# A change to a kernel

A Trainium2 kernel in raw Bass. Each change is traced through the code before it is run; then its result is given, and at the end why.

## The inputs

From the reference program:

~~~python
kernel_name = 'mk_vit_tower_d1_tok_img1024_r4_b16b6e'
~~~

The reference program's inputs, by name, type and shape:

~~~text
x: float32 [32, 3, 224, 224]
L0_tok_W: float32 [256, 588]
L0_tok_b: float32 [256]
L0_attn_wq: float32 [256, 256]
L0_attn_wk: float32 [256, 64]
L0_attn_wv: float32 [256, 64]
L0_attn_wo: float32 [256, 256]
L0_ffn_clip_x: float32 [1]
L0_ffn_clip_down: float32 [1]
L0_ffn_w_gate: float32 [704, 256]
L0_ffn_w_up: float32 [704, 256]
L0_ffn_w_down: float32 [256, 704]
~~~

## The kernel

This version passes the check below. Parts that the changes do not touch are left out, as marked.

~~~python
from contextlib import ExitStack
import numpy as np
import concourse.bass as bass
from concourse import mybir
F32 = mybir.dt.float32
BF16 = mybir.dt.bfloat16
FP16 = mybir.dt.float16
INT8 = mybir.dt.int8
ALU = mybir.AluOpType
ACT = mybir.ActivationFunctionType
AX = mybir.AxisListType
P = 128
IMAGES, CHANNELS, PATCH, GRID = 32, 3, 14, 16
TOKENS = GRID * GRID
TB = TOKENS // P
D = 256
DC = D // P
# ... lines 18 to 20 left out
HEADS, KV, HD = 16, 4, 16
GROUPS = HEADS // KV
QK = HEADS + KV
QKV_COLS = (HEADS + 2 * KV) * HD
I = 704
IM = -(-I // P)
IH = I - (IM - 1) * P
EPS = 1e-5
QMAX = 127.0
# ... lines 30 to 35 stand in the diff
PAIRS_U = 6
PAIRS_S = HEADS // 2
UNIT_TILES = [(0, 0), (1, 0), (1, 1)]
GT = 512
# ... lines 40 to 42 left out
A_COLS = (IM - 1) * GT + GT // 2
# ... lines 44 to 48 left out
        self.known = isinstance(pair, int)
        self.n = 2 * pair + offset
        self.parity = offset % 2
        self.half = pair + offset // 2
# ... lines 53 to 66 left out
        step(x)
def wait(eng, sem, value):
# ... lines 69 to 78 stand in the diff
            return ctx.enter_context(nc.semaphore(name))
        def sb(name, shape, dt):
            return ctx.enter_context(nc.sbuf_tensor(name, shape, dt))
        act_all = sb("act_all", [P, NG * A_COLS], F32)
        wg_t = sb("wg_t", [P, DC, I], BF16)[:, :, :]
        wu_t = sb("wu_t", [P, DC, I], BF16)[:, :, :]
        wd_t = sb("wd_t", [P, IM, D], BF16)
        w_scale = sb("w_scale", [P, 2 * IM + DC], F32)
        down_row = sb("down_row", [P, D], F32)
# ... lines 88 to 92 left out
        eye_b = sb("eye_b", [P, P], BF16)
        ffn = sb("ffn", [P, 5120], F32)
# ... lines 95 to 97 left out
        def part(cols, dt=F32, rows=P):
            words = cols if dt == F32 else cols // 2
            view = act_all[0:rows, at[0]:at[0] + words]
            at[0] += words
            assert at[0] <= H_AT
            return view if dt == F32 else view.bitcast(dt)
# ... lines 104 to 113 left out
        h_t = part(2 * DC * TOKENS, FP16).rearrange("p (s b c t) -> p s b c t", s=2, b=TB, c=DC)
        qkv = part(TB * QKV_COLS).rearrange("p (b e) -> p b e", b=TB)
        rot_a = part(TB * QK * HD).rearrange("p (b h d) -> p b h d", b=TB, h=QK)
        rot_b = part(TB * QK * HD).rearrange("p (b h d) -> p b h d", b=TB, h=QK)
# ... lines 118 to 134 stand in the diff
        tri_f = part(P)
        tri_b = part(P, BF16)
        row_max = part(TB * HEADS).rearrange("p (b h) -> p b h", b=TB)
        row_max1 = part(2 * HEADS).rearrange("p (b h) -> p b h", b=2)
# ... lines 139 to 168 left out
        pair = [ctx.enter_context(nc.psum_tensor(f"pair{k}", [P, 1024], F32)) for k in range(4)]
        bank = [pair[k // 2][:, 512 * (k % 2):512 * (k % 2 + 1)] for k in range(8)]
        shared = bank[0:2]
        st_bank = bank[2:4]
        max_bank = bank[4:6]
        o_bank = bank[6:8]
# ... lines 175 to 180 left out
        weights_quantised = sem("weights_quantised")
        weights_turned = sem("weights_turned")
        weights_ready = sem("weights_ready")
# ... lines 184 to 186 left out
        x_high_ready = sem("x_high_ready")
        x_low_ready = sem("x_low_ready")
# ... lines 189 to 194 stand in the diff
        h_high_ready = sem("h_high_ready")
        h_low_ready = sem("h_low_ready")
# ... lines 197 to 201 left out
        rot_b_ready = sem("rot_b_ready")
        qk_ready = sem("qk_ready")
# ... lines 204 to 210 stand in the diff
        max_ready = sem("max_ready")
        scored = sem("scored")
        exp_done = sem("exp_done")
        masked = sem("masked")
        pv_done = sem("pv_done")
        o_copied = sem("o_copied")
# ... lines 217 to 251 left out
        def fence(eng):
            eng.sem_inc(waits_passed, 1)
        def h_of(img, tb=None):
# ... lines 255 to 259 left out
        def _(sp):
# ... lines 261 to 283 left out
            def next_x(n):
                sp.wait_ge(x_high_ready, n - 1)
                sp.wait_ge(x_low_ready, n - 1)
                load_x(n % 2, n)
            def turn_h(n):
                sp.wait_ge(h_low_ready, n + 1)
                if n > 0:
# ... lines 291 to 304 stand in the diff
                if g == 0:
                    sp.wait_ge(xq_first_ready, 1)
                else:
                    sp.wait_ge(xq_ready, g)
# ... lines 309 to 340 left out
        def _(pe):
            def take_bank(x, job):
                at = JOBS.index(job)
                back = 2
                while True:
                    turn, place = divmod(at - back, len(JOBS))
                    kind, nth = JOBS[place]
                    img = x + (ROLE[kind] + turn)
                    if img.exists():
                        wait(pe, read[kind], img.n * PER_IMAGE[kind] + (nth + 1))
                        break
                    back += 2
                    if turn < -3:
                        break
                return shared[at % 2]
            def patch(x, tb):
# ... lines 357 to 366 left out
                for c in range(KC):
                    k = P if c < KC - 1 else K_LAST
                    for sx, sw in PARTS:
                        mm = pe.matmul(b, xs[0:k, sx, c, tb * P:(tb + 1) * P], we[0:k, sw, c, :],
# ... lines 371 to 374 left out
            def project(x, tb):
# ... lines 376 to 380 left out
                for c in range(DC):
                    for sx, sw in PARTS:
                        mm = pe.matmul(b[:, 0:QKV_COLS], h_t[:, sx, tb, c, :], wqkv[:, sw, c, :],
# ... lines 384 to 467 stand in the diff
                w = x + -1
                b = take_bank(x, ("o_t", tb))
                if tb == 0:
                    pe.wait_ge(o_copied, w.n * 2 + 2)
# ... lines 472 to 503 stand in the diff
                            rows = P if m < IM - 1 else IH
                            mm = pe.transpose(bank[2 + 2 * k + c][:, m * 64:m * 64 + rows // 2].bitcast(BF16),
                                              (gate_q, up_q)[k][0:rows, m, c * P:(c + 1) * P],
                                              eye_b[0:rows, 0:rows])
                else:
                    for m in range(IM):
                        for c in range(DC):
                            at_ = ((m % 4) * DC + c) * 64
                            b = bank[6 + m // 4]
                            if m < IM - 1:
                                pe.transpose(b[:, at_:at_ + 64].bitcast(BF16), down_q[:, c, m * P:(m + 1) * P],
                                             eye_b[:, :])
                            else:
                                for half in range(2):
                                    pe.transpose(b[IH * half:IH * half + IH, at_:at_ + 64].bitcast(BF16),
                                                 down_q[:, c, m * P:I], eye_b[:, :])
                    for c in range(DC):
                        mm = pe.matmul(bank[7][:, D + c * P:D + (c + 1) * P], ones, down_diag[:, c, :],
                                       start=True, stop=True, skip_group_check=True)
                mm.then_inc(weights_turned, 1)
            def centre_weights():
                pe.wait_ge(consts_ready, 1)
                for c in range(DC):
                    mm = pe.matmul(bank[2][:, 0:QKV_COLS], ones, raw_wqkv[:, c, :], start=(c == 0),
                                   stop=(c == DC - 1))
                mm.then_inc(centre_done, 1)
            centre_weights()
            def step(x):
                z, y, w = (x + 2).exists(), (x + 1).exists(), (x + -1).exists()
                X = x.exists()
# ... lines 534 to 601 stand in the diff
                          start=True, stop=True, skip_group_check=True).then_inc(peak_spread, 1)
            pe.wait_ge(scales, 1)
# ... lines 604 to 662 left out
        def _(act):
# ... lines 664 to 678 left out
            def projected(x, tb):
                z = x + 2
                act.wait_ge(done["qkv"], z.n * 2 + (tb + 1))
                if tb == 0:
                    act.wait_ge(rstd_ready, z.n + 1)
                    wait(act, rot_a_ready, z.n)
                    wait(act, rot_b_ready, z.n)
                    wait(act, v_ready, z.n)
                act.activation(qkv[:, tb, :], shared[JOBS.index(("qkv", tb)) % 2][:, 0:QKV_COLS],
                               ACT.Copy, scale=rstd[:, tb:tb + 1]).then_inc(read["qkv"], 1)
# ... lines 689 to 750 stand in the diff
            act.activation(x_parts[0][:, 0], xt[0], ACT.Copy).then_inc(x_high_ready, 1)
            act.wait_ge(consts_loaded, CONSTS)
            act.wait_ge(centred, 1)
            act.activation(wqkv[:, 0], raw_wqkv, ACT.Copy, scale=W_UNIT).then_inc(weights_high, 1)
            act.activation(wo[:, 0], raw_wo, ACT.Copy, scale=W_UNIT).then_inc(weights_high, 1)
            act.activation(small[:, 2:4], small[:, 0:2], ACT.Exp, scale=-1.0).then_inc(sig_ready, 1)
            act.wait_ge(consts_ready, 1)
# ... lines 758 to 786 stand in the diff
                    projected(x, 0)
# ... lines 788 to 808 stand in the diff
            def copy_up(g, m):
                j = POOL_M.index(m)
                act.wait_ge(up_done, g * IM + (m + 1))
                wait(act, act_by_pool, g * len(POOL_M) + (j - 1))
                act.activation(up_sb[j], bank[5 + m % 3][:, :], ACT.Copy, scale=gate_scale[:, IM + m:IM + m + 1]
                               ).then_inc(up_copied, 1)
            def pass_b(half, k):
                g = 2 * half + k
                for m in range(IM):
                    cols = GT if m < IM - 1 else GT // 2
# ... lines 819 to 849 left out
        def _(pool):
# ... lines 851 to 857 stand in the diff
                z = x + 2
                pool.wait_ge(read["qkv"], z.n * 2 + 2)
                wait(pool, qk_ready, z.n)
                pool.tensor_tensor(rot_a, qk_of_qkv, rope_s[:, 0].to_broadcast([P, TB, QK, HD]),
                                   ALU.mult).then_inc(rot_a_ready, 1)
            def rotate_cross(x):
# ... lines 864 to 866 left out
                for half in range(2):
                    to = slice(8 * half, 8 * half + 8)
                    of = slice(8 - 8 * half, 16 - 8 * half)
                    op = pool.tensor_tensor(rot_b[:, :, :, to], qk_of_qkv[:, :, :, of],
                                            rope_s[:, 1, :, :, to].to_broadcast([P, TB, QK, 8]), ALU.mult)
                op.then_inc(rot_b_ready, 1)
            def flat(t):
# ... lines 874 to 882 stand in the diff
            def x_low(v):
                pool.wait_ge(x_high_ready, v.n + 1)
                pool.tensor_tensor(x_parts[v.parity][:, 1], xt[v.parity], x_parts[v.parity][:, 0],
                                   ALU.subtract).then_inc(x_low_ready, 1)
# ... lines 887 to 892 left out
            def step(x):
                v, z, w = (x + 3).exists(), (x + 2).exists(), (x + -1).exists()
                X = x.exists()
# ... lines 896 to 955 left out
        def _(dve):
            steps = [0]
            def link(op):
                steps[0] += 1
                op.then_inc(prep, 1)
                dve.wait_ge(prep, steps[0])
            def weights_low(nth, parts, raw_):
                dve.wait_ge(weights_high, nth)
                flat_ = "p c e -> p (c e)"
                dve.scalar_tensor_tensor(parts[:, 1].rearrange(flat_), raw_.rearrange(flat_), W_UNIT,
                                         parts[:, 0].rearrange(flat_), ALU.mult, ALU.subtract).then_inc(
                                             weights_split, 1)
# ... lines 968 to 975 stand in the diff
            weights_low(1, we, raw_we)
            dve.wait_ge(x_high_ready, 1)
            dve.tensor_tensor(x_parts[0][:, 1], xt[0], x_parts[0][:, 0], ALU.subtract).then_inc(x_low_ready, 1)
# ... lines 979 to 995 left out
            def quantise_weights(k):
                natural, q, tiles = FFN[k]
                dve.wait_ge(ffn_loaded, FFN_WEIGHTS)
                of = slice(IM * k, IM * k + tiles)
                link(dve.tensor_reduce(w_scale[:, of], natural, AX.X, ALU.max, apply_absolute_value=True))
                link(dve.tensor_scalar(w_scale[:, of], w_scale[:, of], 1.0 / QMAX, None, ALU.mult))
                link(dve.reciprocal(w_inv[:, of], w_scale[:, of]))
                for m in range(tiles):
                    op = dve.tensor_scalar(natural[:, m, :], natural[:, m, :], w_inv[:, IM * k + m:IM * k + m + 1],
# ... lines 1005 to 1035 stand in the diff
                first = 2 * (p % 2)
                dve.wait_ge(unit_scored, y.n * PAIRS_U + (p + 1))
                dve.tensor_reduce(to.rearrange("p (g k) -> p k g", g=GROUPS)[:, first:first + 2, :],
                                  pair[2][:, :].rearrange("p (k g t) -> p k g t", k=2, g=GROUPS), AX.X,
                                  ALU.max).then_inc(unit_reduced, 1)
            def merge_maxima(x):
                y = x + 1
                dve.wait_ge(unit_reduced, y.n * PAIRS_U + PAIRS_U)
                dve.tensor_tensor(row_max[:, 1, :], row_max1[:, 0, :], row_max1[:, 1, :], ALU.max).then_inc(
                    max_merged, 1)
# ... lines 1046 to 1057 stand in the diff
                fence(dve)
                for tb in range(TB):
# ... lines 1060 to 1072 left out
            def o_sums(x, tb):
                w = x + -1
                dve.wait_ge(done["o_t"], w.n * 2 + (tb + 1))
                o = shared[JOBS.index(("o_t", tb)) % 2][:, :].rearrange("p (h d) -> p h d", h=HEADS)
                dve.reciprocal(sums[:, tb], o[:, :, HD:HD + 1]).then_inc(sums_ready, 1)
            def o_normalise(x, tb):
                w = x + -1
# ... lines 1080 to 1086 stand in the diff
            def residual(x):
                w = x + -1
                wait(dve, h1_stored[w.parity], w.half * 16)
                dve.wait_ge(done["out"], w.n + 1)
                fence(dve)
                dve.scalar_tensor_tensor(h1[w.parity].rearrange("p b e -> p (b e)"),
                                         shared[JOBS.index(("out", 0)) % 2][:, :], 1.0 / W_UNIT, h_of(w),
                                         ALU.mult, ALU.add).then_inc(read["out"], 1)
# ... lines 1095 to 1102 stand in the diff
                fence(dve)
                for tb in range(TB):
                    dve.bn_stats(stats2[:, tb, :], h1[w.parity][:, tb, :]).then_inc(stats2_done, 1)
# ... lines 1106 to 1122 left out
            def peak_of(x):
                w = x + -1
                dve.wait_ge(xn2_ready, w.n * 2 + 2)
                fence(dve)
                dve.tensor_reduce(peak[:, bass.ds(w.n, 1)], h_of(w), AX.X, ALU.max,
# ... lines 1128 to 1161 stand in the diff
                if y:
                    reduce_pair(x, 5)
                    merge_maxima(x)
                    maxima_to_stack(x)
                if w:
                    norm2_stats(x)
                    norm2_moments(x)
# ... lines 1169 to 1179 stand in the diff
            dve.wait_ge(peak_spread, 1)
            link(dve.tensor_reduce(small[:, 5:6], bank[1][:, 0:P], AX.X, ALU.max))
            link(dve.tensor_scalar(small[:, 6:7], small[:, 5:6], small[:, 10:11], None, ALU.mult))
            link(dve.reciprocal(small[:, 7:8], small[:, 6:7]))
            dve.engine_nop().then_inc(x_inverse_ready, 1)
            dve.tensor_scalar(x8[0], h_all[:, 0:GTT * D], small[:, 7:8], QMAX, ALU.mult, ALU.min).then_inc(
# ... lines 1186 to 1195 stand in the diff
                dve.wait_ge(silu_ready, g * IM + (m + 1))
                dve.scalar_tensor_tensor(act_all[:, bass.ds(g * A_COLS + m * GT, cols)],
                                         bank[5 + m % 3][:, 0:cols], gate_scale[:, IM + m:IM + m + 1],
                                         silu[m % 3][:, 0:cols], ALU.mult, ALU.mult).then_inc(act_ready, 1)
            def act_peak_of(g, part_):
                first, last = ((0, 3), (3, IM))[part_]
                cols = min(last * GT, A_COLS) - first * GT
# ... lines 1203 to 1283 left out
    half = HD // 2
# ... lines 1285 to 1304 left out
~~~

## The check

Each version is built for the chip and then run in the instruction-level simulator with its race detector on. The run must end, and the outputs must be finite and agree with the reference within bounds. A version can fail by a data race, a semaphore race, a deadlock, NaN or inf, wrong values, a read of memory that it has not written, or a refusal by the build. The simulator fills memory that was never written with NaN and refuses most reads of bytes that still belong to an earlier tile.

## Change 1, to the kernel above

~~~diff
--- before.py
+++ after.py
@@ -30,6 +30,7 @@
 PARTS = ((0, 0), (0, 1), (1, 0))
 ROUND = 1.5 * 2.0 ** 23
 MASKED = -1e30
+FAR = 60000.0
 W_UNIT = 64.0
 M_UNIT = 64.0
 SCALE = HD ** -0.5
@@ -69,10 +70,9 @@
     if isinstance(value, int) and value <= 0:
         return
     eng.wait_ge(sem, value)
-JOBS = [("patch", 0), ("max_t", 0), ("max_t", 1), ("o_t", 0), ("o_t", 1),
-        ("stack_t", 0), ("qkv", 0), ("qkv", 1), ("on_t", 0), ("out", 0)]
-ROLE = {"patch": 2, "qkv": 2, "max_t": 1, "stack_t": 1, "o_t": -1, "on_t": -1, "out": -1}
-PER_IMAGE = {"patch": 1, "qkv": 2, "max_t": 2, "stack_t": 3, "o_t": 2, "on_t": 1, "out": 1}
+JOBS = [("patch", 0), ("o_t", 0), ("o_t", 1), ("qkv", 0), ("qkv", 1), ("out", 0)]
+ROLE = {"patch": 2, "qkv": 2, "o_t": -1, "out": -1}
+PER_IMAGE = {"patch": 1, "qkv": 2, "o_t": 2, "out": 1}
 def vit_layer(nc, x_t, w_emb, w_qkv, w_o, w_gate, w_up, w_down, clips, rope, eye, tri, out):
     with ExitStack() as ctx:
         def sem(name):
@@ -118,17 +118,17 @@
         qk = part(TB * QK * HD).rearrange("p (b h d) -> p b h d", b=TB, h=QK)
         qk_of_qkv = qkv[:, :, 0:QK * HD].rearrange("p b (h d) -> p b h d", h=QK)
         rope_s = part(2 * TB * HD).rearrange("p (s b h d) -> p s b h d", s=2, b=TB, h=1)
-        stack = part(TB * QK * 64, FP16).rearrange("p (b h k) -> p b h k", b=TB, h=QK)
+        stacks = [part(TB * QK * 64, FP16).rearrange("p (b h k) -> p b h k", b=TB, h=QK) for _ in range(2)]
         max_stack = part(TB * QK * 32, FP16).rearrange("p (b h k) -> p b h k", b=TB, h=QK)
-        max_op = part(5 * TOKENS, FP16).rearrange("p (g t) -> p g t", g=5)
-        q_op = [part(8 * TOKENS, FP16).rearrange("p (g t) -> p g t", g=8) for _ in range(2)]
-        k_op = [part(2 * TOKENS, FP16).rearrange("p (g t) -> p g t", g=2) for _ in range(2)]
+        max_op = part(5 * TOKENS, FP16).rearrange("p (b g t) -> p b g t", b=TB, g=5)
+        qk_op = [part(10 * TOKENS, FP16).rearrange("p (g t) -> p g t", g=10) for _ in range(2)]
         v_aug = [part(TB * KV * 32).rearrange("p (b h d) -> p b h d", b=TB, h=KV) for _ in range(2)]
-        probs = part(8 * 4 * P).rearrange("p (h k s) -> p h k s", h=8, k=4)
-        diagonals = probs.rearrange("p h (a b) s -> p (h a) b s", a=2)[:, :, 0, :]
+        probs = [t.rearrange("p (h k s) -> p h k s", h=8, k=4) for t in (part(8 * 4 * P), ffn[:, 0:8 * 4 * P])]
+        diagonals = [p.rearrange("p h (a b) s -> p (h a) b s", a=2)[:, :, 0, :] for p in probs]
         o_sb = part(GROUPS * TOKENS).rearrange("p (g t) -> p g t", g=GROUPS)
         on = part(TB * D).rearrange("p (b e) -> p b e", b=TB)
-        on_t = part(2 * DC * TOKENS, FP16).rearrange("p (s c t) -> p s c t", s=2, c=DC)
+        on_parts = ffn[:, 4096:4608].bitcast(FP16).rearrange("p (s e) -> p s e", s=2)
+        on_t = part(2 * DC * TOKENS, FP16).rearrange("p (s b c t) -> p s b c t", s=2, b=TB, c=DC)
         h1 = [part(TB * D).rearrange("p (b e) -> p b e", b=TB) for _ in range(2)]
         eye_f = part(P)
         eye_h = part(P, FP16)
@@ -189,6 +189,11 @@
         on_high_ready = sem("on_high_ready")
         done = {k: sem(f"{k}_done") for k in ROLE}
         read = {k: sem(f"{k}_read") for k in ROLE}
+        max_turned = [sem("max_turned0"), sem("max_turned1")]
+        first_turned = [sem("first_turned0"), sem("first_turned1")]
+        second_turned = [sem("second_turned0"), sem("second_turned1")]
+        on_low_ready = sem("on_low_ready")
+        on_turned = [sem("on_turned0"), sem("on_turned1")]
         stats_done = sem("stats_done")
         var_ready = sem("var_ready")
         rstd_ready = sem("rstd_ready")
@@ -204,7 +209,6 @@
         high_ready = sem("high_ready")
         low_ready = sem("low_ready")
         stack_copied = sem("stack_copied")
-        stack_high = sem("stack_high")
         unit_scored = sem("unit_scored")
         unit_reduced = sem("unit_reduced")
         max_merged = sem("max_merged")
@@ -291,14 +295,44 @@
                     sp.wait_ge(done["qkv"], n * 2)
                 sp.dma_start_transpose(h_t.rearrange("p s b c t -> p (s b c) t"),
                                        h_parts.rearrange("p s e -> p (s e)")).then_inc(h_turned[n % 2], 16)
+            def turn_max(n):
+                sp.wait_ge(high_ready, n + 1)
+                if n > 0:
+                    sp.wait_ge(unit_scored, n * PAIRS_U)
+                sp.dma_start_transpose(max_op.rearrange("p b g t -> p (b g) t"),
+                                       max_stack.rearrange("p b h k -> p (b h k)")).then_inc(max_turned[n % 2], 16)
+            def turn_stack(n):
+                sp.wait_ge(stack_copied, n + 1)
+                sp.wait_ge(low_ready, n + 1)
+                sp.wait_ge(max_ready, n + 1)
+                if n >= 2:
+                    sp.wait_ge(scored, (n - 1) * PAIRS_S)
+                for first, last, turned in ((4, 10, first_turned), (0, 4, second_turned)):
+                    for tb in range(TB):
+                        sp.dma_start_transpose(
+                            qk_op[n % 2][:, first:last, tb * P:(tb + 1) * P],
+                            stacks[n % 2][:, tb, 2 * first:2 * last, :].rearrange("p h k -> p (h k)")
+                        ).then_inc(turned[n % 2], 16)
+            def turn_on(n):
+                sp.wait_ge(on_low_ready, n + 1)
+                if n > 0:
+                    sp.wait_ge(done["out"], n)
+                sp.dma_start_transpose(on_t.rearrange("p s b c t -> p (s b c) t"),
+                                       on_parts.rearrange("p s e -> p (s e)")).then_inc(on_turned[n % 2], 16)
             next_x(2)
             for n in range(-2, IMAGES + 1):
                 if n + 2 < IMAGES:
                     turn_h(n + 2)
+                if n >= 1:
+                    turn_on(n - 1)
                 if n + 5 < IMAGES:
                     next_x(n + 5)
                 if n >= 1:
                     store_h1(n - 1, (n - 1) % 2)
+                if 0 <= n + 1 < IMAGES:
+                    turn_stack(n + 1)
+                if n + 2 < IMAGES:
+                    turn_max(n + 2)
             for k in range(2):
                 sp.wait_ge(h1_stored[k], 8 * IMAGES)
             def turn_x(g, k):
@@ -384,84 +418,57 @@
                                        start=(c == 0 and (sx, sw) == PARTS[0]),
                                        stop=(c == DC - 1 and (sx, sw) == PARTS[-1]))
                 mm.then_inc(done["qkv"], 1)
-            def max_turn(x, tb):
-                y = x + 1
-                b = take_bank(x, ("max_t", tb))
-                if tb == 0:
-                    pe.wait_ge(high_ready, y.n * 2 + 2)
-                    pe.wait_ge(low_ready, y.n + 1)
-                for g in range(5):
-                    mm = pe.transpose(b[:, g * 64:(g + 1) * 64].bitcast(FP16),
-                                      max_stack[:, tb, 4 * g:4 * g + 4, :].rearrange("p h k -> p (h k)"), eye_h)
-                mm.then_inc(done["max_t"], 1)
-            def stack_turn(x, y, part_):
-                if part_ == 0:
-                    b = take_bank(x, ("stack_t", 0))
-                    pe.wait_ge(stack_copied, y.n * 2 + 2)
-                else:
-                    b = max_bank[part_ - 1]
-                if part_ == 1:
-                    pe.wait_ge(stack_high, y.n + 1)
-                    pe.wait_ge(max_ready, y.n + 1)
-                pairs = [range(8, 10), range(0, 4), range(4, 8)][part_]
-                for k, p in enumerate(pairs):
-                    for tb in range(TB):
-                        o = (k * TB + tb) * 64
-                        mm = pe.transpose(b[:, o:o + 64].bitcast(FP16),
-                                          stack[:, tb, 2 * p:2 * p + 2, :].rearrange("p h k -> p (h k)"), eye_h)
-                mm.then_inc(done["stack_t"], 1)
             def unit_pair(x, p):
                 y = x + 1
                 qt, kt = UNIT_TILES[p // 2]
+                if x.known and y.n == 0 and p == 0:
+                    pe.wait_ge(weights_ready, 2)
                 if p == 0:
-                    pe.wait_ge(read["max_t"], y.n * 2 + 1)
-                    wait(pe, read["stack_t"], y.n * 3)
-                if p == 2:
-                    pe.wait_ge(read["max_t"], y.n * 2 + 2)
+                    pe.wait_ge(max_turned[y.parity], y.half * 16 + 16)
                 wait(pe, unit_reduced, y.n * PAIRS_U + p)
-                if qt == kt:
-                    for j in range(2):
-                        pe.matmul(max_bank[j], eye_b[:, :], tri_b.rearrange(
-                            "p (a t) -> p a t", a=1).to_broadcast([P, GROUPS, P]), start=True, stop=False,
-                            skip_group_check=True)
                 for g in range(GROUPS):
                     for j in range(2):
                         kv = 2 * (p % 2) + j
                         rows = slice(32 * kv, 32 * kv + 32)
-                        mm = pe.matmul(max_bank[j][:, g * P:(g + 1) * P], max_op[rows, g, qt * P:(qt + 1) * P],
-                                       max_op[rows, 4, kt * P:(kt + 1) * P],
-                                       start=(qt != kt), stop=True, skip_group_check=True)
+                        mm = pe.matmul(max_bank[j][:, g * P:(g + 1) * P], max_op[rows, qt, g, :],
+                                       max_op[rows, kt, 4, :], start=True, stop=(qt != kt), skip_group_check=True)
+                if qt == kt:
+                    halves = (slice(0, 64), slice(64, 128)) if p % 2 == 0 else (slice(64, 128), slice(0, 64))
+                    for j in range(2):
+                        for t in halves:
+                            mm = pe.matmul(max_bank[j][t, :].rearrange("p (g t) -> p g t", g=GROUPS)[:, :, t],
+                                           eye_b[t, t], tri_b[t, t].rearrange("p (a t) -> p a t", a=1).to_broadcast(
+                                               [64, GROUPS, 64]), start=False, stop=True, skip_group_check=True)
                 mm.then_inc(unit_scored, 1)
             def score_pair(x, i):
                 if i == 0:
-                    pe.wait_ge(read["stack_t"], x.n * 3 + 2)
+                    pe.wait_ge(first_turned[x.parity], x.half * 32 + 32)
                 if i == PAIRS_S // 2:
-                    pe.wait_ge(read["stack_t"], x.n * 3 + 3)
+                    pe.wait_ge(second_turned[x.parity], x.half * 32 + 32)
                 wait(pe, exp_done, x.n * PAIRS_S + i)
-                q, k, kp = q_op[x.parity], k_op[x.parity], i % 2
+                op, k, pair_ = qk_op[x.parity], 8 + i % 2, (i + PAIRS_S // 2) % PAIRS_S
                 halves = (slice(0, 64), slice(64, 128))
                 for rows, b in zip(halves, st_bank):
-                    pe.matmul(b[:, 0:TOKENS], k[rows, kp, 0:P], q[rows, i, :], start=True, stop=True)
+                    pe.matmul(b[:, 0:TOKENS], op[rows, k, 0:P], op[rows, pair_, :], start=True, stop=True)
                 for rows, b in zip(halves, st_bank):
-                    mm = pe.matmul(b[:, TOKENS:3 * P], k[rows, kp, P:TOKENS], q[rows, i, P:TOKENS],
+                    mm = pe.matmul(b[:, TOKENS:3 * P], op[rows, k, P:TOKENS], op[rows, pair_, P:TOKENS],
                                    start=True, stop=True)
                 mm.then_inc(scored, 1)
-            def attend(x, g):
-                pe.wait_ge(masked, x.n * 8 + (2 * g + 2))
-                if g == 0:
+            def attend(x, half):
+                pe.wait_ge(masked, x.n * 8 + (4 * half + 4))
+                if half == 0:
                     pe.wait_ge(v_ready, x.n + 1)
-                if g % 2 == 0:
-                    wait(pe, o_copied, x.n * 2 + (g // 2 - 1))
-                cols = (g % 2) * TOKENS
-                b = o_bank[g // 2]
+                wait(pe, o_copied, x.n * 2 + (half - 1))
+                b = o_bank[half]
                 v = v_aug[x.parity]
+                p = probs[half].rearrange("p (g h) k s -> p g h k s", g=2)
                 for kv in range(KV):
-                    pe.matmul(b[32 * kv:32 * kv + 32, cols:cols + TOKENS], v[:, 0, kv, :],
-                              probs[:, 4 * (g % 2) + kv, 0:2, :], start=True, stop=False,
+                    pe.matmul(b[32 * kv:32 * kv + 32, :].rearrange("p (g t) -> p g t", g=2), v[:, 0, kv, :],
+                              p[:, :, kv, 0:2, :].rearrange("p g k s -> p g (k s)"), start=True, stop=False,
                               skip_group_check=True)
                 for kv in range(KV):
-                    mm = pe.matmul(b[32 * kv:32 * kv + 32, cols + P:cols + TOKENS], v[:, 1, kv, :],
-                                   probs[:, 4 * (g % 2) + kv, 2, :], start=False, stop=True,
+                    mm = pe.matmul(b[32 * kv:32 * kv + 32, :].rearrange("p (g t) -> p g t", g=2)[:, :, P:TOKENS],
+                                   v[:, 1, kv, :], p[:, :, kv, 2, :], start=False, stop=True,
                                    skip_group_check=True)
                 mm.then_inc(pv_done, 1)
             def o_turn(x, tb):
@@ -472,32 +479,19 @@
                 for g in range(GROUPS):
                     mm = pe.transpose(b[:, g * P:(g + 1) * P], o_sb[:, g, tb * P:(tb + 1) * P], eye_f)
                 mm.then_inc(done["o_t"], 1)
-            def on_turn(x):
-                w = x + -1
-                b = take_bank(x, ("on_t", 0))
-                pe.wait_ge(read["o_t"], w.n * 2 + 2)
-                for c in range(DC):
-                    for tb in range(TB):
-                        mm = pe.transpose(b[:, (c * TB + tb) * P:(c * TB + tb + 1) * P],
-                                          on[:, tb, c * P:(c + 1) * P], eye_f)
-                mm.then_inc(done["on_t"], 1)
             def out_project(x):
                 w = x + -1
                 b = take_bank(x, ("out", 0))
-                pe.wait_ge(read["on_t"], w.n + 1)
+                pe.wait_ge(on_turned[w.parity], w.half * 16 + 16)
                 for tb in range(TB):
                     for c in range(DC):
                         for sx, sw in PARTS:
-                            mm = pe.matmul(b[:, tb * D:(tb + 1) * D], on_t[:, sx, c, tb * P:(tb + 1) * P],
+                            mm = pe.matmul(b[:, tb * D:(tb + 1) * D], on_t[:, sx, tb, c, :],
                                            wo[:, sw, c, :], start=(c == 0 and (sx, sw) == PARTS[0]),
                                            stop=(c == DC - 1 and (sx, sw) == PARTS[-1]))
                 mm.then_inc(done["out"], 1)
             def turn_weights(k):
-                if k == 0:
-                    pe.wait_ge(exp_done, IMAGES * PAIRS_S)
-                    pe.wait_ge(read["stack_t"], IMAGES * 3)
-                    pe.wait_ge(o_copied, IMAGES * 2)
-                    pe.wait_ge(weights_quantised, 1)
+                pe.wait_ge(weights_quantised, k + 1)
                 if k < 2:
                     for c in range(DC):
                         for m in range(IM):
@@ -534,68 +528,52 @@
                 if z:
                     patch(x, 0)
                 if w:
-                    attend(x + -1, 3)
-                if X:
-                    stack_turn(x, x, 1)
+                    attend(x + -1, 1)
                 if z:
                     patch(x, 1)
                 if X:
                     score_pair(x, 0)
-                    stack_turn(x, x, 2)
                 if y:
-                    max_turn(x, 0)
-                    max_turn(x, 1)
+                    unit_pair(x, 0)
                 if X:
                     score_pair(x, 1)
                 if w:
                     o_turn(x, 0)
+                if X:
+                    score_pair(x, 2)
                 if y:
-                    unit_pair(x, 0)
-                if X:
-                    score_pair(x, 2)
+                    unit_pair(x, 1)
                 if w:
                     o_turn(x, 1)
-                if x.known and x.n == IMAGES:
-                    turn_weights(0)
-                if y:
-                    stack_turn(x, x + 1, 0)
                 if X:
                     score_pair(x, 3)
                 if y:
-                    unit_pair(x, 1)
-                if X:
-                    attend(x, 0)
+                    unit_pair(x, 2)
                 if z:
                     project(x, 0)
                 if X:
                     score_pair(x, 4)
                 if y:
-                    unit_pair(x, 2)
+                    unit_pair(x, 3)
                 if z:
                     project(x, 1)
                 if X:
+                    attend(x, 0)
                     score_pair(x, 5)
-                if w:
-                    on_turn(x)
-                if x.known and x.n == IMAGES:
-                    turn_weights(1)
-                if y:
-                    unit_pair(x, 3)
-                if X:
-                    attend(x, 1)
-                    score_pair(x, 6)
                 if y:
                     unit_pair(x, 4)
+                if X:
+                    score_pair(x, 6)
                 if w:
                     out_project(x)
-                if x.known and x.n == IMAGES:
-                    turn_weights(2)
-                if X:
-                    score_pair(x, 7)
                 if y:
                     unit_pair(x, 5)
                 if X:
-                    attend(x, 2)
+                    score_pair(x, 7)
+                if x.known and x.n == -2:
+                    turn_weights(0)
+                    turn_weights(1)
+                    turn_weights(2)
             over_images(pe, step)
             def spread_peak(col):
                 pe.matmul(bank[1][:, 0:P], small[:, col:col + 1].to_broadcast([P, P]), eye_k[:, :],
@@ -689,62 +667,42 @@
             def values(x):
                 y = x + 1
                 act.wait_ge(read["qkv"], y.n * 2 + 2)
-                wait(act, pv_done, y.n * 4 - 4)
+                wait(act, pv_done, y.n * 2 - 2)
                 act.activation(v_aug[y.parity][:, :, :, 0:HD],
                                qkv[:, :, QK * HD:QKV_COLS].rearrange("p b (h d) -> p b h d", h=KV),
                                ACT.Copy).then_inc(v_ready, 1)
             def high(x):
                 z = x + 2
                 act.wait_ge(qk_ready, z.n + 1)
-                wait(act, done["max_t"], z.n * 2)
-                wait(act, stack_copied, z.n * 2)
-                wait(act, stack_high, z.n)
+                wait(act, max_turned[z.parity - 1], (z + -1).half * 16 + 16)
+                wait(act, stack_copied, z.n)
+                wait(act, low_ready, z.n)
                 act.activation(max_stack[:, :, :, 0:16], qk[:, :, :, :], ACT.Copy).then_inc(high_ready, 1)
-                act.activation(max_stack[:, :, HEADS:QK, 16:32], qk[:, :, HEADS:QK, :],
-                               ACT.Copy).then_inc(high_ready, 1)
-            def high_again(x):
-                y = x + 1
-                act.wait_ge(high_ready, y.n * 2 + 1)
-                wait(act, done["stack_t"], y.n * 3)
-                act.activation(stack[:, :, 0:HEADS, 32:48], max_stack[:, :, 0:HEADS, 0:16],
-                               ACT.Copy).then_inc(stack_high, 1)
-            def max_turned(x):
-                y = x + 1
-                act.wait_ge(done["max_t"], y.n * 2 + 2)
-                act.wait_ge(read["max_t"], y.n * 2 + 1)
-                act.activation(max_op[:, :, P:TOKENS],
-                               shared[JOBS.index(("max_t", 1)) % 2][:, 0:320].bitcast(FP16).rearrange(
-                                   "p (g t) -> p g t", g=5), ACT.Copy).then_inc(read["max_t"], 1)
-            def stacked(y, k):
-                act.wait_ge(done["stack_t"], y.n * 3 + (k + 1))
-                if k == 0:
-                    wait(act, scored, y.n * PAIRS_S - PAIRS_S)
-                    act.activation(k_op[y.parity].rearrange("p g t -> p (g t)"),
-                                   shared[JOBS.index(("stack_t", 0)) % 2][:, 0:256].bitcast(FP16),
-                                   ACT.Copy).then_inc(read["stack_t"], 1)
-                else:
-                    act.activation(q_op[y.parity][:, 4 * (k - 1):4 * k, :].rearrange("p g t -> p (g t)"),
-                                   max_bank[k - 1][:, :].bitcast(FP16), ACT.Copy).then_inc(read["stack_t"], 1)
             def exp_pair(x, i):
                 act.wait_ge(scored, x.n * PAIRS_S + (i + 1))
-                if i % 2 == 0:
-                    wait(act, pv_done, x.n * 4 + (i // 2 - 1))
-                o = 2 * i % 8
-                act.activation(probs[:, o:o + 2, 0:3, :].rearrange("p h k s -> p h (k s)"),
+                if i % 4 == 0:
+                    wait(act, pv_done, x.n * 2 + (i // 4 - 1))
+                o = 2 * (i % 4)
+                act.activation(probs[i // 4][:, o:o + 2, 0:3, :].rearrange("p h k s -> p h (k s)"),
                                pair[1][:, :].rearrange("p (h c) -> p h c", h=2)[:, :, 0:3 * P],
                                ACT.Exp, scale=SCALE).then_inc(exp_done, 1)
             def o_copy(img, b):
-                act.wait_ge(pv_done, img.n * 4 + (2 * b + 2))
+                act.wait_ge(pv_done, img.n * 2 + (b + 1))
                 if b == 0:
                     wait(act, done["o_t"], img.n * 2)
-                act.activation(o_sb[:, 2 * b:2 * b + 2, :].rearrange("p g t -> p (g t)"), o_bank[b][:, :],
+                act.activation(o_sb[:, 2 - 2 * b:4 - 2 * b, :].rearrange("p g t -> p (g t)"), o_bank[b][:, :],
                                ACT.Copy).then_inc(o_copied, 1)
-            def on_turned(x):
+            def on_high(x):
                 w = x + -1
-                act.wait_ge(done["on_t"], w.n + 1)
-                wait(act, done["out"], w.n)
-                act.activation(on_t[:, 0].rearrange("p c t -> p (c t)"), shared[JOBS.index(("on_t", 0)) % 2][:, :],
-                               ACT.Copy).then_inc(on_high_ready, 1)
+                act.wait_ge(read["o_t"], w.n * 2 + 2)
+                wait(act, on_turned[w.parity - 1], (w + -1).half * 16 + 16)
+                act.activation(on_parts[:, 0], on.rearrange("p b e -> p (b e)"), ACT.Copy).then_inc(on_high_ready, 1)
+            def weights_turned_copy():
+                for k, t in enumerate((wg_t, wu_t)):
+                    act.wait_ge(weights_turned, k + 1)
+                    for c in range(DC):
+                        op = act.activation(t[:, c, :], bank[2 + 2 * k + c][:, 0:I // 2].bitcast(BF16), ACT.Copy)
+                op.then_inc(weights_ready, 1)
             act.wait_ge(emb_loaded, 16)
             act.activation(we[:, 0], raw_we, ACT.Copy, scale=W_UNIT).then_inc(weights_high, 1)
             act.wait_ge(xt_loaded[0], 16)
@@ -758,29 +716,23 @@
             def step(x):
                 v, z, y, w = (x + 3).exists(), (x + 2).exists(), (x + 1).exists(), (x + -1).exists()
                 X = x.exists()
-                if X:
-                    stacked(x, 1)
                 if w:
                     o_copy(x + -1, 1)
                 if z:
                     embedded(x)
                 if X:
                     exp_pair(x, 0)
-                    stacked(x, 2)
                     exp_pair(x, 1)
                 if y:
-                    max_turned(x)
                     values(x)
                 if X:
                     exp_pair(x, 2)
-                if y:
-                    high_again(x)
                 if v:
                     x_high(x)
                 if X:
                     exp_pair(x, 3)
-                if y:
-                    stacked(x + 1, 0)
+                if w:
+                    on_high(x)
                 if X:
                     exp_pair(x, 4)
                 if z:
@@ -788,21 +740,15 @@
                     projected(x, 1)
                 if X:
                     exp_pair(x, 5)
-                if w:
-                    on_turned(x)
-                if X:
+                    o_copy(x, 0)
                     exp_pair(x, 6)
-                    o_copy(x, 0)
                     exp_pair(x, 7)
                 if z:
                     high(x)
+                if x.known and x.n == -2:
+                    weights_turned_copy()
             over_images(act, step)
             act.activation(small[:, 14:15], small[:, 0:1], ACT.Silu)
-            for k, t in enumerate((wg_t, wu_t)):
-                act.wait_ge(weights_turned, k + 1)
-                for c in range(DC):
-                    op = act.activation(t[:, c, :], bank[2 + 2 * k + c][:, 0:I // 2].bitcast(BF16), ACT.Copy)
-            op.then_inc(weights_ready, 1)
             def widen_first():
                 act.wait_ge(x_first_quantised, 1)
                 act.activation(xq[0].rearrange("p t e -> p (t e)"), x8[0], ACT.Copy).then_inc(xq_first_ready, 1)
@@ -851,7 +797,7 @@
             def mask(x, r):
                 pool.wait_ge(exp_done, x.n * PAIRS_S + (r + 1))
                 fence(pool)
-                p = diagonals[:, 4 * (r % 4):4 * (r % 4) + 4, :]
+                p = diagonals[r // 4][:, 4 * (r % 4):4 * (r % 4) + 4, :]
                 pool.affine_select(out=p, in_=p, pattern=[[0, 4], [1, P]], compare_op=ALU.is_ge,
                                    fill=0.0, base=0, channel_multiplier=-1).then_inc(masked, 1)
             def rotate(x):
@@ -874,9 +820,8 @@
                 return t.rearrange("p b h d -> p (b h d)")
             def add_rotated(x):
                 z = x + 2
-                wait(pool, high_ready, z.n * 2)
+                wait(pool, high_ready, z.n)
                 wait(pool, low_ready, z.n)
-                wait(pool, stack_copied, z.n * 2)
                 pool.wait_ge(rot_b_ready, z.n + 1)
                 pool.wait_ge(rot_a_ready, z.n + 1)
                 pool.tensor_tensor(flat(qk), flat(rot_a), flat(rot_b), ALU.add).then_inc(qk_ready, 1)
@@ -968,8 +913,16 @@
             dve.memset(ones, 1.0)
             dve.memset(neg_half, -0.5)
             dve.memset(round_bias, ROUND)
-            link(dve.memset(stack.rearrange("p b h k -> p (b h k)"), 0.0))
-            dve.memset(stack[:, :, HEADS:QK, 48:49], -M_UNIT)
+            for k in range(2):
+                link(dve.memset(stacks[k].rearrange("p b h k -> p (b h k)"), 0.0))
+                dve.memset(stacks[k][:, :, HEADS:QK, 48:49], -M_UNIT)
+            link(dve.memset(max_stack.rearrange("p b h k -> p (b h k)"), 0.0))
+            for block_ in range(TOKENS // 64):
+                at_ = max_stack[64 * (block_ % 2):64 * (block_ % 2) + 64, block_ // 2]
+                if block_ < 3:
+                    dve.memset(at_[:, 0:HEADS, 16 + 5 * block_:21 + 5 * block_], -FAR)
+                if block_ > 0:
+                    dve.memset(at_[:, HEADS:QK, 16:16 + 5 * block_], FAR)
             for k in range(2):
                 link(dve.memset(v_aug[k].rearrange("p b h d -> p (b h d)"), 0.0))
                 link(dve.memset(v_aug[k][:, :, :, HD:HD + 1], 1.0))
@@ -1005,31 +958,39 @@
                                            ROUND, ALU.mult, ALU.add)
                 link(op)
                 link(dve.tensor_scalar(q, natural, ROUND, QMAX, ALU.subtract, ALU.min))
-                if k == 2:
+                if k < 2:
+                    dve.engine_nop().then_inc(weights_quantised, 1)
+                else:
                     for c in range(DC):
                         op = dve.tensor_scalar(down_diag[:, c, :], eye_f, w_scale[:, 2 * IM + c:2 * IM + c + 1],
                                                None, ALU.mult)
                     op.then_inc(weights_quantised, 1)
             def low(x):
                 z = x + 2
-                dve.wait_ge(high_ready, z.n * 2 + 1)
-                dve.tensor_tensor(max_stack[:, :, 0:HEADS, 16:32], qk[:, :, 0:HEADS, :],
-                                  max_stack[:, :, 0:HEADS, 0:16], ALU.subtract).then_inc(low_ready, 1)
+                stack = stacks[z.parity]
+                dve.wait_ge(high_ready, z.n + 1)
+                wait(dve, first_turned[z.parity], z.half * 32)
+                wait(dve, second_turned[z.parity], z.half * 32)
+                fence(dve)
+                dve.tensor_tensor(stack[:, :, 0:HEADS, 32:48], qk[:, :, 0:HEADS, :],
+                                  max_stack[:, :, 0:HEADS, 0:16], ALU.subtract)
+                dve.tensor_tensor(stack[:, :, HEADS:QK, 0:16], qk[:, :, HEADS:QK, :],
+                                  max_stack[:, :, HEADS:QK, 0:16], ALU.subtract).then_inc(low_ready, 1)
             def fill_stack(x):
-                y = x + 1
-                dve.wait_ge(high_ready, y.n * 2 + 2)
-                dve.wait_ge(low_ready, y.n + 1)
-                wait(dve, done["stack_t"], y.n * 3)
-                dve.tensor_copy(stack[:, :, :, 0:32], max_stack).then_inc(stack_copied, 1)
-                dve.tensor_tensor(stack[:, :, HEADS:QK, 32:48], qk[:, :, HEADS:QK, :],
-                                  max_stack[:, :, HEADS:QK, 0:16], ALU.subtract).then_inc(stack_copied, 1)
-            def max_turned(x):
-                y = x + 1
-                dve.wait_ge(done["max_t"], y.n * 2 + 1)
-                wait(dve, unit_scored, y.n * PAIRS_U)
-                dve.tensor_copy(max_op[:, :, 0:P],
-                                shared[JOBS.index(("max_t", 0)) % 2][:, 0:320].bitcast(FP16).rearrange(
-                                    "p (g t) -> p g t", g=5)).then_inc(read["max_t"], 1)
+                z = x + 2
+                stack = stacks[z.parity]
+                dve.wait_ge(high_ready, z.n + 1)
+                wait(dve, first_turned[z.parity], z.half * 32)
+                wait(dve, second_turned[z.parity], z.half * 32)
+                fence(dve)
+                for heads, first in ((slice(0, HEADS), 0), (slice(HEADS, QK), 16)):
+                    for tb in range(TB):
+                        n_ = heads.stop - heads.start
+                        op = dve.tensor_copy(
+                            stack[:, tb, heads, first:first + 32].rearrange("p h (a d) -> p h a d", a=2),
+                            max_stack[:, tb, heads, 0:16].rearrange("p h (a d) -> p h a d", a=1).to_broadcast(
+                                [P, n_, 2, 16]))
+                op.then_inc(stack_copied, 1)
             def reduce_pair(x, p):
                 y = x + 1
                 to = [row_max[:, 0, :], row_max1[:, 0, :], row_max1[:, 1, :]][p // 2]
@@ -1046,12 +1007,17 @@
             def maxima_to_stack(x):
                 y = x + 1
                 dve.wait_ge(max_merged, y.n + 1)
-                dve.tensor_scalar(stack[:, :, 0:HEADS, 48], row_max, 1.0 / M_UNIT, None, ALU.mult).then_inc(
+                dve.tensor_scalar(stacks[y.parity][:, :, 0:HEADS, 48], row_max, 1.0 / M_UNIT, None, ALU.mult).then_inc(
                     max_ready, 1)
             def h_low(x):
                 z = x + 2
                 dve.wait_ge(h_high_ready, z.n + 1)
                 dve.tensor_tensor(h_parts[:, 1], h_of(z), h_parts[:, 0], ALU.subtract).then_inc(h_low_ready, 1)
+            def turned_down():
+                dve.wait_ge(weights_turned, 3)
+                dve.tensor_copy(wd_t[:, 0:4, :].rearrange("p m h -> p (m h)"), bank[6][:, :].bitcast(BF16))
+                dve.tensor_copy(wd_t[:, 4:6, :].rearrange("p m h -> p (m h)"), bank[7][:, 0:D].bitcast(BF16))
+                dve.tensor_copy(down_row[:, :], bank[7][:, D:2 * D]).then_inc(weights_ready, 1)
             def norm_stats(x):
                 z = x + 2
                 dve.wait_ge(read["patch"], z.n + 1)
@@ -1080,7 +1046,8 @@
                 o = shared[JOBS.index(("o_t", tb)) % 2][:, :].rearrange("p (h d) -> p h d", h=HEADS)
                 dve.wait_ge(sums_ready, w.n * 2 + (tb + 1))
                 if tb == 0:
-                    wait(dve, done["on_t"], w.n)
+                    wait(dve, on_high_ready, w.n)
+                    wait(dve, on_low_ready, w.n)
                 dve.tensor_tensor(on[:, tb, :].rearrange("p (h d) -> p h d", h=HEADS), o[:, :, 0:HD],
                                   sums[:, tb].to_broadcast([P, HEADS, HD]),
                                   ALU.mult).then_inc(read["o_t"], 1)
@@ -1095,8 +1062,8 @@
             def on_low(x):
                 w = x + -1
                 dve.wait_ge(on_high_ready, w.n + 1)
-                dve.tensor_tensor(on_t[:, 1].rearrange("p c t -> p (c t)"), shared[JOBS.index(("on_t", 0)) % 2][:, :],
-                                  on_t[:, 0].rearrange("p c t -> p (c t)"), ALU.subtract).then_inc(read["on_t"], 1)
+                dve.tensor_tensor(on_parts[:, 1], on.rearrange("p b e -> p (b e)"), on_parts[:, 0],
+                                  ALU.subtract).then_inc(on_low_ready, 1)
             def norm2_stats(x):
                 w = x + -1
                 dve.wait_ge(read["out"], w.n + 1)
@@ -1128,34 +1095,29 @@
                                   apply_absolute_value=True).then_inc(peak_ready, 1)
             def step(x):
                 z, y, w = (x + 2).exists(), (x + 1).exists(), (x + -1).exists()
-                if y:
-                    max_turned(x)
-                    fill_stack(x)
                 if z:
                     norm_stats(x)
+                if w:
+                    o_sums(x, 0)
+                    o_normalise(x, 0)
+                    o_sums(x, 1)
+                    o_normalise(x, 1)
+                if z:
                     h_low(x)
                     norm_moments(x)
                     norm_var(x)
-                if w:
-                    o_sums(x, 0)
-                if w:
-                    o_normalise(x, 0)
-                if w:
-                    o_sums(x, 1)
-                    o_normalise(x, 1)
-                if y:
-                    reduce_pair(x, 0)
                 if x.known and x.n == -2:
                     quantise_weights(0)
                     quantise_weights(1)
+                    quantise_weights(2)
                 if y:
+                    reduce_pair(x, 0)
                     reduce_pair(x, 1)
-                    reduce_pair(x, 2)
-                if y:
-                    reduce_pair(x, 3)
                 if w:
                     on_low(x)
                 if y:
+                    reduce_pair(x, 2)
+                    reduce_pair(x, 3)
                     reduce_pair(x, 4)
                 if w:
                     residual(x)
@@ -1169,11 +1131,12 @@
                     norm2_var(x)
                 if z:
                     low(x)
+                    fill_stack(x)
                 if w:
                     normalise2(x)
                     peak_of(x)
-                if x.known and x.n == IMAGES - 2:
-                    quantise_weights(2)
+                if x.known and x.n == -2:
+                    turned_down()
             over_images(dve, step)
             dve.wait_ge(peak_ready, IMAGES)
             dve.tensor_reduce(small[:, 4:5], peak[:, 0:IMAGES], AX.X, ALU.max).then_inc(scales, 1)
@@ -1186,10 +1149,6 @@
                 x_first_quantised, 1)
             dve.tensor_scalar(gate_scale[:, :], w_scale[:, 0:2 * IM], small[:, 6:7], None, ALU.mult).then_inc(
                 x_scale_ready, 1)
-            dve.wait_ge(weights_turned, 3)
-            dve.tensor_copy(wd_t[:, 0:4, :].rearrange("p m h -> p (m h)"), bank[6][:, :].bitcast(BF16))
-            dve.tensor_copy(wd_t[:, 4:6, :].rearrange("p m h -> p (m h)"), bank[7][:, 0:D].bitcast(BF16))
-            dve.tensor_copy(down_row[:, :], bank[7][:, D:2 * D]).then_inc(weights_ready, 1)
             def product(g, m):
                 cols = GT if m < IM - 1 else GT // 2
                 dve.wait_ge(up_done, g * IM + (m + 1))
~~~

### Trace

1. Hunks in order.
 - `FAR = 60000.0` is new.
 - JOBS drops max_t, stack_t and on_t (10 to 6 jobs); ROLE and PER_IMAGE follow.
 - Buffers: two `stacks`; `max_op` reordered by block; q_op and k_op merge into `qk_op`; `probs` becomes two, the second in `ffn[:, 0:4096]`; `on_parts` sits in `ffn[:, 4096:4608]`; `on_t` is reordered.
 - Semaphores: max_turned, first_turned, second_turned, on_turned, on_low_ready are new; stack_high is gone.
 - SP gains turn_max, turn_stack, turn_on.
 - PE: max_turn, stack_turn, on_turn are removed; unit_pair masks after the products; attend works by halves; turn_weights moves to x = -2; the step is reordered.
 - ACT: on_high and weights_turned_copy are added, the copies out of the old transposes removed.
 - Pool: mask and add_rotated counts change.
 - DVE: memsets for the stacks and FAR, new low and fill_stack, quantise_weights all at x = -2, turned_down, and a reordered step.

2. Bank rotation. The new JOBS has an even length of 6, so parity is patch 0, o_t 1 and 0, qkv 1 and 0, out 1. `take_bank` walks back by 2 within the same list, and every remaining kind has a `read` increment: patch, qkv (`projected`), o_t (`o_normalise`), out (`residual`). The PE program order patch, o_t 0, o_t 1, project 0, project 1, out matches the list.

3. Is the split product still right? q heads hold high, high, low at 0:16, 16:32, 32:48; k heads hold low, high, high. The sum is qh·kl + qh·kh + ql·kh, and slot 48 gives the maximum against `-M_UNIT`. `low` and `fill_stack` write disjoint columns. The pairing `pair_ = (i + 4) % 8` keeps `i % 2`, so kv matches; half 0 is then groups 2 and 3, and `o_sb[:, 2 - 2 * b:4 - 2 * b, :]` puts them there.

4. Does FAR mask the correct blocks? Query block 0 has -60000 at 16:21, key block 1 has +60000 at 16:21, so query 0 against key 1 gets 5 × -3.6e9. Key block 0 has none. In tile (1, 0) query block 2 uses 26:31 and key block 1 uses 16:21: zero. 60000 fits in fp16. The 64-wide diagonal blocks get tri_b through `start=False` onto bits the products set. The values hold.

5. ffn reuse. `probs[1]` is first written by exp_pair(0, 4). At x = -1 PE holds `pe.wait_ge(weights_ready, 2)` before unit_pair 0, and those two increments come from weights_turned_copy and turned_down, both after quantising. The scores of image 0 follow on PE, so the exponentials follow too. Closed for the natural weights; where gate_q, up_q and down_q live is left out.

6. Semaphores of the SP transposes. Image n adds 32 to `first_turned[n % 2]`, and PE waits `half * 32 + 32`: 32 for images 0 and 1, 64 for 2 and 3. For image 2, turn_stack waits `scored` at 8, that is all of image 0's scores, before overwriting `qk_op[0]`. The transposes all issue from SP, one stream, so the silent corruption that the Trainium skill's DMA page describes for two transposing streams in flight at once does not arise. Matching counts.

7. Space. `part` grows by one stack, 2 × 20 × 64 fp16 = 1280 words. The bound H_AT and several parts are left out, so no total can be formed.

8. PE step order against DVE step order. PE for a middle trip now runs: patch, attend(w, 1), patch, score 0, unit_pair 0, score 1, o_turn 0, score 2, **unit_pair 1**, **o_turn 1**, score 3, unit_pair 2. DVE runs: norm_stats, o_sums 0, o_normalise 0, o_sums 1, o_normalise 1, h_low, norm_moments, norm_var, reduce_pair 0, reduce_pair 1. Does unit_pair 1 need something that stands behind o_turn 1?

9. The waits: unit_pair has `wait(pe, unit_reduced, y.n * PAIRS_U + p)`. The only increment of unit_reduced is the one at the end of `reduce_pair`, six per image. o_sums has `dve.wait_ge(done["o_t"], w.n * 2 + (tb + 1))`, and done["o_t"] rises only in `o_turn`.

10. First trips. x = -2: y does not exist (n = -1), so no units. x = -1: y.n = 0 and w is absent, so DVE skips the o calls and reaches reduce_pair 0; unit_pair 1 waits for 1 and gets it. x = 0: y.n = 1, w.n = -1 is absent; unit_pair 1 waits for 7 and DVE delivers it. Both pass.

11. x = 1: y.n = 2, w.n = 0. Before the step unit_reduced is 12. unit_pair 0 waits for 12 and goes. o_turn 0 raises done["o_t"] to 1. Then unit_pair 1 waits for 2 × 6 + 1 = 13. DVE passes o_sums(1, 0) at value 1, does o_normalise 0, then in o_sums(1, 1) waits for done["o_t"] ≥ 2. That increment belongs to o_turn(1, 1), behind unit_pair 1 in the PE stream. The increment to 13 belongs to reduce_pair(1, 0), behind o_sums(1, 1) in the DVE stream. Each holds the other.

12. Could something break the cycle? `wait` drops only integers ≤ 0, and 13 is not. The skill describes DVE as strict FIFO and PE as only pulling LDWEIGHTS ahead, with matmuls in order; neither stream skips a wait. In the old order unit_pair 1 followed o_turn 1, which kept the two streams consistent. No other engine increments either semaphore in printed lines.

13. Remaining places, briefly. SP iteration n puts turn_on(n-1) before turn_stack(n+1), whose max_ready comes from the same step's DVE; no further cycle there. `high` waits on `max_turned[z.parity - 1]`, value 0 at n = 0, 16 at n = 1: right. The 64-row mask matmuls start with the half that shares rows with the preceding K=32 products, then use the other half; the overlap of row tiles in one bank is a possible but uncertain conflict.

14. Weighing: the PE/DVE cycle at x = 1 is certain on every schedule. A row-tile bank conflict or a space refusal would come earlier but nothing printed shows either. The forecast is a run that stops in step x = 1 with PE waiting on unit_reduced 13 and DVE on the o_t count 2.

Verdict before the run: it deadlocks (chance of passing: 4 in 100).

### Result

The version deadlocked.

~~~text
DeadlockException: Deadlock detected!
simulate(): machine quiescent with 45 timeline(s) still parked — deadlock:
  core 0 I-111: parked on SemWait { wait: SyncWait { sync_type: semaphore, id: 137, ant_name: Some("h_low_ready"), wait_mode: sem_ge_imm, wait_value: Some(4), wait_reg: None }, receive_overhead_ns: 0 }
  core 0 I-1377: parked on SemWait { wait: SyncWait { sync_type: semaphore, id: 150, ant_name: Some("unit_reduced"), wait_mode: sem_ge_imm, wait_value: Some(13), wait_reg: None }, receive_overhead_ns: 29 }
~~~

## Trying a fix

Step 11 found this fault. I-1377 is PE in `unit_pair(x, 1)` at x = 1, parked on `unit_reduced` 13; I-111 is SP in `turn_h(3)`, parked on `h_low_ready` 4 because `h_low` stands behind the blocked `o_sums(x, 1)`. A repair must issue `o_turn(x, 1)` first.

~~~diff
--- before.py
+++ after.py
@@ -542,8 +542,8 @@
                 if X:
                     score_pair(x, 2)
+                if w:
+                    o_turn(x, 1)
                 if y:
                     unit_pair(x, 1)
-                if w:
-                    o_turn(x, 1)
                 if X:
                     score_pair(x, 3)
~~~

With `o_turn(x, 1)` first, DVE passes both `o_sums` calls and reaches `reduce_pair(x, 0)`, which supplies 13. The turn itself needs only `read["patch"]` and `o_copied`, both raised early in the ACT step. No count or space changes. Steps beyond x = 1 have not run, so a race in the transposes could still show. In `unit_pair`, four products with `start=True` share a bank, so a later mask may overwrite products; softmax tolerates a shifted maximum within range. A pass is likely. Chance of passing: 73 in 100.

The patched version passed the check.

The run confirms the swap in the simulator (the patched version was not run on a chip). It cures the fault, giving up only the unit between the two turns; moving `reduce_pair(x, 0)` before `o_sums(x, 1)` on DVE is another place, untested, so "A repair must issue `o_turn(x, 1)` first" is too strong. Of `read["patch"]` and `o_copied`, the second turn itself waits only for `read["patch"]`: the `o_copied` wait stands under `if tb == 0:`, in the first turn, and holds for the second too. That ACT raises `read["patch"]` early is a guess at left-out lines.

## Why change 1 failed

The rule comes from the code: each engine's waits stand in its stream in order, so two engines that wait on each other need consistent orders. The Trainium skill adds that VectorE's queue is strict FIFO and that TensorE pulls only LDWEIGHTS ahead, so a chip would likely hang too (not run).

The trace in hindsight. The forecast was right, by the right cause; steps 8 to 11 decided it. Step 4 is false where it lets the mask add onto bits the products set. Each product of `unit_pair` has `start=True`, which clears the written-bits of the whole 2 KiB bank in the quadrants it writes, so after the last group only that group's columns have their bits set. In the other three groups the `start=False` mask overwrites the diagonal blocks instead of adding to them. The maximum only shifts the exponent and cancels in the normalisation while the exponentials stay in range, so the pass of the patched version does not show that these maxima are right.

Step 1 is loose on Pool: `mask` changes its buffer, not a count. Step 2 took the `read["patch"]` increment from left-out lines, step 5 left the place of `gate_q`, `up_q` and `down_q` open, and step 7 could form no total. The patched version passes with the same buffers, so the build accepts the space and the simulator finds no fault in the ffn reuse. It also keeps the 64-row mask matmuls that step 13 doubted; the pass shows that the simulator accepts them, while the row-tile question on a chip stays open.

To carry over. When a change reorders one engine's calls, compare its order with that of each engine it exchanges semaphores with, at the first trip where all pipelined images exist and also at the trips at either end, where some calls are absent. For each moved wait, ask whether its increment stands, directly or through further engines, behind a wait that only a later call of the moved stream can meet.
